# A change to a kernel

A Trainium2 kernel in raw Bass. Each change is traced through the code before it is run; then its result is given, and at the end why.

## The kernel

This version passes the check below. Parts that the changes do not touch are left out, as marked.

~~~python
import itertools
import numpy as np
import concourse.bass as bass
from concourse import mybir
from contextlib import ExitStack
F32 = mybir.dt.float32
F32R = mybir.dt.float32r
I32 = mybir.dt.int32
U32 = mybir.dt.uint32
ALU = mybir.AluOpType
ACT = mybir.ActivationFunctionType
AX = mybir.AxisListType
# ... lines 13 to 20 left out
MONO = [()] + [(a,) for a in range(3)] + list(itertools.combinations_with_replacement(range(3), 2)) \
    + list(itertools.combinations_with_replacement(range(3), 3))
# ... lines 23 to 77 left out
class Stage:
    def __init__(self, old):
        self.old, self.stack, self.all = old, ExitStack(), []
    def enter_context(self, semaphore):
        self.all.append(self.stack.enter_context(semaphore))
        return self.all[-1]
    def clear_old(self, pool):
        for s in self.old.all if self.old else ():
# ... lines 86 to 91 left out
def token_mixer_and_attention(nc, keep, A, h, ident, W4, st, w1, wr, row):
    ctx = ExitStack()
    with ctx:
        def sb(name, shape, dt=F32):
            return ctx.enter_context(nc.sbuf_tensor(name, shape, dt))
        def sem(name):
            return keep.enter_context(nc.semaphore(name))
# ... lines 99 to 134 left out
        S = sb("S", [128, L])
# ... lines 136 to 156 left out
        ps = [ctx.enter_context(nc.psum_tensor(f"psA{i}", [128, 512], F32)) for i in range(8)]
# ... lines 158 to 175 left out
        block = ctx.enter_context(nc.Block())
        @block.sync
        def _(sp):
# ... lines 179 to 211 left out
        def _(pool):
            pool.memset(ident[:], 0.0).then_inc(s_g, 1)
            pool.wait_ge(s_g, 1)
            pool.affine_select(out=ident[:], in_=ident[:], compare_op=ALU.not_equal, fill=1.0, base=0,
# ... lines 216 to 248 left out
            pool.tensor_tensor(diag[:], ident[0:D, 0:D].unsqueeze(1).broadcast_to([D, 12, D]),
# ... lines 250 to 264 left out
        def _(pe):
            pe.wait_ge(s_x, 16 * B)
            pe.wait_ge(s_id, 1)
            for c in range(CH):
                for j in range(B // 2):
                    g = c * (B // 2) + j
                    last = nc.tensor.transpose(ps[g // 4][0:P, (g % 4) * 128:(g % 4 + 1) * 128],
                                               xd[:, j, c * P:(c + 1) * P], ident[:])
# ... lines 273 to 275 left out
            nc.tensor.transpose(ps[5][0:17, 0:D], statC[:], ident[0:D, 0:D])
            pe.wait_ge(s_rep, 1)
            for c in range(CH):
                last = nc.tensor.transpose(ps[3 + c // 4][:, (c % 4) * P:(c % 4 + 1) * P],
                                           statT[:, c].rearrange("p j s -> p (j s)"), ident[0:P, 0:P])
# ... lines 281 to 324 left out
            for c in range(CH):
                last = nc.tensor.transpose(ps[c // 4][:, (c % 4) * P:(c % 4 + 1) * P],
                                           phi[:, c, :, :].rearrange("p b s -> p (b s)"), ident[0:P, 0:P])
# ... lines 328 to 334 left out
            for b in range(B):
# ... lines 336 to 341 left out
                for i in range(3):
                    bank = (2, 3, 6)[i]
                    for k in range(2):
                        last = nc.tensor.matmul(ps[bank][0:NR, 0:E], vu[:, k, b, i, :], wv[:, k, :],
# ... lines 346 to 368 left out
            for t in range(NT + 2):
# ... lines 370 to 377 left out
                if 1 <= t <= NT:
# ... lines 379 to 382 left out
                    for k in range(2):
                        last = nc.tensor.transpose(ps[6 + u % 2][0:96, k * P:(k + 1) * P],
                                                   yn[:, u % 2, 96 * k:96 * k + 96], ident[0:P, 0:P])
# ... lines 386 to 398 left out
        def _(act):
            link = Chain(act, s_a)
            act.wait_ge(s_id, 1)
            nc.scalar.activation(rden[0:1, 0, 0:1], ident[0:1, 0:1], ACT.Sqrt)
# ... lines 403 to 483 left out
        def _(dve):
# ... lines 485 to 653 left out
class Moe:
    def __init__(self, name, top, width, gated):
        self.name, self.top, self.width, self.gated = name, top, width, gated
        self.tiles = (NT * P * top - NE) // SLOT + NE
        self.turns = (self.tiles - 2) // RING
        self.rest = self.tiles - RING * self.turns
# ... lines 660 to 670 left out
def moe(nc, keep, A, h, ident, cfg, out, st=None, w1=None, wr=None, row=None, room=None, share=None, Y=None,
        s_back=None, mv=None, rstd=None, X=None):
    name, top, S, turns, rest = cfg.name, cfg.top, cfg.tiles, cfg.turns, cfg.rest
    ctx = ExitStack()
    with ctx:
        def sb(n, shape, dt=F32):
            return ctx.enter_context(nc.sbuf_tensor(f"{name}_{n}", shape, dt))
        def sem(n):
            return keep.enter_context(nc.semaphore(f"{name}_{n}"))
# ... lines 680 to 685 left out
        with ExitStack() as late:
            lane1 = late.enter_context(nc.sbuf_tensor(f"{name}_lane1", [P, top, NT, SLOT], BF16))
            xg = late.enter_context(nc.sbuf_tensor(f"{name}_xg", [SLOT, RING, cfg.wide], F32))
            y = late.enter_context(nc.sbuf_tensor(f"{name}_y", [SLOT, RING, E], F32))
            hres = None if cfg.gated else late.enter_context(nc.sbuf_tensor(f"{name}_hres", [SLOT, RING, E], F32))
# ... lines 691 to 739 left out
        eid = sb("eid", [1, S + 2], I32)
        xB = None if cfg.gated else sb("xB", [128, 2, SLOT], F32R)
        part = None if cfg.gated else sb("part", [P, PARTS, NT], BF16)
        prob = None if cfg.gated else sb("prob", [128, S])
        tile0 = None if cfg.gated else sb("tile0", [P, top, NT, S], BF16)
        with ExitStack() as first:
            xnT = first.enter_context(nc.sbuf_tensor(f"{name}_xnT", [96, 2 * GROUP, 2, P], F32))
            lgT = first.enter_context(nc.sbuf_tensor(f"{name}_lgT", [128, NT // GROUP, P], F32))
            bias_hi, bias_lo = (None if cfg.gated else first.enter_context(
                nc.sbuf_tensor(f"{name}_bias_{x}", [NE, cfg.cols], F32R)) for x in ("hi", "lo"))
        with ExitStack() as early:
            def table(n, shape, dt):
                return early.enter_context(nc.sbuf_tensor(f"{name}_{n}", shape, dt))
            tile0 = table("tile0", [P, top, NT, S], BF16) if cfg.gated else tile0
            tile1 = table("tile1", [P, top, NT, 2, S], BF16)
        xT = sb("xT", [128, 2, 3, SLOT], F32R)
        act_g = sb("act_g", [SLOT, cfg.width]) if cfg.gated else None
        hid = sb("hid", [SLOT, cfg.width])
        with ExitStack() as early:
            tileP = None if cfg.gated else early.enter_context(
                nc.sbuf_tensor(f"{name}_tileP", [P, NT, PARTS, S], BF16))
        hidT = sb("hidT", [128, cfg.width])
        if X is None:
            X = nc.dram_tensor(f"{name}_X", (NTOK, cfg.wide), F32, kind="Internal").ap()
        if Y is None:
            Y = nc.dram_tensor(f"{name}_Y", (top * NTOK + (S + RING) * SLOT, E), F32, kind="Internal").ap()
        psX = ctx.enter_context(nc.psum_tensor(f"{name}_psX", [128, 512], F32))
        psG = [ctx.enter_context(nc.psum_tensor(f"{name}_psG{i}", [128, 2, 512], F32)) for i in range(2)]
# ... lines 768 to 773 stand in the diff
        s_v, s_ln, s_sd, s_n = sem("v"), sem("ln"), sem("sd"), sem("n")
        s_xn, s_na, s_wt = (sem(k) if cfg.gated else None for k in ("xn", "na", "wt"))
        s_rt, s_rc, s_lg, s_ls, s_ex, s_m, s_rank, s_pos = (sem(k) for k in (
            "rt", "rc", "lg", "ls", "ex", "m", "rank", "pos"))
        s_eid, s_num, s_b, s_who = sem("eid"), sem("num"), sem("b"), sem("who")
        s_lt, s_lc = sem("lt"), sem("lc")
        s_col, s_turn = sem("col"), sem("turn")
        s_w1 = {} if cfg.gated else {e: sem(f"w1_{e}") for e in range(LOADED, NE)}
        s_wb, s_wh, s_wl, s_xo = (None if cfg.gated else sem(k) for k in ("wb", "wh", "wl", "xo"))
        s_xh = sem("xh")
        s_xt, s_xc, s_gu, s_sg, s_h, s_ht, s_hc, s_c, s_y = (sem(k) for k in (
            "xt", "xc", "gu", "sg", "h", "ht", "hc", "c", "y"))
        s_part, s_prob, s_b2, s_hr, s_wbr = (None if cfg.gated else sem(k) for k in ("part", "prob", "b2", "hr", "wbr"))
        stored = 16 * len(ROW_PARTS) * (B if cfg.gated else B + 1)
        block = ctx.enter_context(nc.Block())
        @block.sync
        def _(sp):
            if not cfg.gated:
                sp.dma_start(wr[:], A[f"{name}_wr"]).then_inc(s_r, 16)
                sp.dma_start(row[:], A[f"{name}_row"].partition_broadcast(P)).then_inc(s_r, 16)
                sp.dma_start(bias_lo[:].bitcast(F32), A[f"{name}_b1"]).then_inc(s_wb, 16)
                for e in range(LOADED, NE):
                    sp.dma_start(w1[:, e, 1, :].bitcast(F32), A[f"{name}_w1"][0:128, e]).then_inc(s_w1[e], 16)
                    sp.dma_start(w1[0:64, e, 3, :].bitcast(F32), A[f"{name}_w1"][128:E, e]).then_inc(s_w1[e], 16)
            def store(tokens, b, to):
                for ps in ROW_PARTS:
                    sp.dma_start(X[b * L:(b + 1) * L, to:to + E].rearrange("(c p) e -> p c e", p=P)[ps],
                                 tokens[ps, b * CH:(b + 1) * CH, :]).then_inc(s_X, 16)
            if not cfg.gated:
# ... lines 803 to 820 left out
        def _(pool):
# ... lines 822 to 853 left out
            def gather(j, wanted):
# ... lines 855 to 867 left out
            pool.wait_ge(s_X, stored)
            pool.wait_ge(s_pos, 1)
            for j in range(RING):
                gather(j, take[:, j:j + 1])
            pool.wait_ge(s_pos, 2)
            with pool.Fori(0, turns) as i:
                for j in range(RING):
                    if cfg.gated:
                        pool.wait_ge(s_xt, RING * i + (j + 1))
                    else:
                        pool.wait_ge(s_hr, RING * i + (j + 1))
                    pool.wait_ge(s_st[j], 16 * i + 16)
                    pool.tensor_copy(rows[:, j, 0:1], take[:, bass.ds(RING * i + (RING + j), 1)]).then_inc(s_col, 1)
                    pool.tensor_copy(rows[:, j, 1:2], give[:, bass.ds(RING * i + j, 1)]).then_inc(s_col, 1)
                    pool.wait_ge(s_col, 2 * RING * i + (2 * j + 2))
                    pool.sem_inc(s_turn, 1)
                    gather(j, rows[:, j, 0:1])
                    pool.wait_ge(s_y, RING * i + (j + 2))
                    pool.sem_inc(s_turn, 1)
                    scatter(j)
            for j in range(rest):
                pool.wait_ge(s_st[j], 16 * (turns + 1))
            pool.tensor_copy(rows[:, 0:rest, 1], give[:, RING * turns:S]).then_inc(s_col, 1)
            pool.wait_ge(s_col, 2 * RING * turns + 1)
            for j in range(rest):
                pool.wait_ge(s_y, RING * turns + j + 2)
                scatter(j)
            for j in range(RING):
                pool.wait_ge(s_in[j], 16 * (turns + 1))
# ... lines 897 to 902 stand in the diff
                    if t >= GROUP:
                        pe.wait_ge(s_rc, t - GROUP + 1)
                    for k in range(2):
                        last = nc.tensor.transpose(psG[t % 2][0:96, t // 2 % 2, k * P:(k + 1) * P],
                                                   xn[:, t, 96 * k:96 * k + 96], ident[0:P, 0:P])
                    last.then_inc(s_rt, 1)
            def logits(g):
                pe.wait_ge(s_rc, GROUP * g + GROUP)
                if g == 0 and not cfg.gated:
                    pe.wait_ge(s_r, 32)
                if g >= 2:
                    pe.wait_ge(s_lc, g - 1)
                for k in range(2):
                    for z in range(GROUP):
                        last = nc.tensor.matmul((psY, psX)[g % 2][32 * z:32 * z + 32, 0:P], wr[:, k, :],
                                                xnT[:, GROUP * (g % 2) + z, k, :], start=(k == 0), stop=(k == 1))
                last.then_inc(s_lt, 1)
            def logits_back(g):
# ... lines 921 to 926 stand in the diff
                    logits(g - 1)
                if g >= 2:
                    logits_back(g - 2)
# ... lines 930 to 944 stand in the diff
                    last = nc.tensor.matmul(psY[:, 0:2 * S], lane1[:, k, t, :],
                                            tile1[:, k, t, :, :].rearrange("p n s -> p (n s)"),
                                            start=(k == 0 and t == 0), stop=(k == top - 1 and t == NT - 1))
            last.then_inc(s_rank, 1)
            def to_columns(buf):
                nc.tensor.transpose(psX[:, 0:SLOT], xg[:, buf, 0:128], ident[:])
                last = nc.tensor.transpose(psX[0:64, SLOT:2 * SLOT], xg[:, buf, 128:E], ident[:])
                last.then_inc(s_xt, 1)
            def first_products(buf, e, order=FIRST):
                half = cfg.cols // 2
                for g in range(2):
                    for x, (m, k) in enumerate(order):
                        if order is ROUNDED_FIRST and k == 1 and g == 0:
                            pe.wait_ge(s_wl, NE)
                        tokens, rows_ = xT[:, buf, m, :], 128
                        if k == 3 and not cfg.gated:
                            tokens, rows_ = xB[0:BLO + 1, buf, :], BLO + 1
                        last = nc.tensor.matmul(psG[buf][:, g, 0:half], tokens,
                                                w1[0:rows_, bass.ds(e, 1), k, g * half:(g + 1) * half].rearrange(
                                                    "d o f -> d (o f)"),
                                                start=(x == 0), stop=(x == len(FIRST) - 1))
                    last.then_inc(s_gu, 1)
            def probabilities():
                pe.wait_ge(s_part, 1)
                for t in range(NT):
                    last = nc.tensor.matmul(psY[:, 256:256 + PARTS * S], lane1[:, 0, t, :],
                                            tileP[:, t, :, :].rearrange("p n s -> p (n s)"),
# ... lines 972 to 977 stand in the diff
                to_columns(j)
            pe.wait_ge(s_xc, 1)
            pe.wait_ge(s_eid, 1)
            if cfg.gated:
                pe.wait_ge(s_w, 16 * NE)
            else:
                pe.wait_ge(s_wbr, 32)
                pe.wait_ge(s_wh, NE)
                pe.wait_ge(s_xo, 1)
            pe.sem_inc(s_ht, 1)
            pe.sem_inc(s_c, 1)
            owner = [nc.tensor.alloc_register(f"{name}_owner{j}") for j in range(2)]
# ... lines 990 to 995 stand in the diff
                for j in range(count):
                    if j < ahead:
                        pe.wait_ge(s_in[(j + 2) % RING], 16 * i + 16 * (1 + (j + 2) // RING))
                        pe.wait_ge(s_xc, RING * i + (j + 2))
                        to_columns((j + 2) % RING)
                    pe.wait_ge(s_h, RING * i + (j + 2))
                    pe.wait_ge(s_hc, RING * i + (j + 1))
                    for k in range(cfg.kc):
                        last = nc.tensor.transpose(psH[:, k // 3, (k % 3) * 128:(k % 3 + 1) * 128],
                                                   hid[:, k * 128:(k + 1) * 128], ident[:])
                    last.then_inc(s_ht, 1)
                    here = nc.tensor.snap(owner[j % 2], min_val=0, max_val=NE - 1)
                    if j < ahead + 1:
                        nc.tensor.reg_load(owner[1 - j % 2], eid[0:1, bass.ds(RING * i + (j + 1), 1)])
                        pe.wait_ge(s_xc, RING * i + (j + 2))
                        first_products(1 - j % 2, nc.tensor.snap(owner[1 - j % 2], min_val=0, max_val=NE - 1))
                    pe.wait_ge(s_hc, RING * i + (j + 2))
                    pe.wait_ge(s_y, RING * i + (j + 1))
                    for k in range(cfg.kc):
                        last = nc.tensor.matmul(psY[:, 0:E], hidT[:, k * 128:(k + 1) * 128],
                                                w2[:, bass.ds(here, 1), k, :].rearrange("f o e -> f (o e)"),
                                                start=(k == 0), stop=(k == cfg.kc - 1))
                    last.then_inc(s_c, 1)
            with pe.Fori(0, turns) as i:
                turn(i, RING, RING)
            turn(turns, rest, rest - 2)
        @block.scalar
        def _(act):
# ... lines 1024 to 1030 left out
            if cfg.gated:
# ... lines 1032 to 1037 left out
                nc.scalar.activation(warm[:], ident[0:1, 0:1], ACT.Exp)
# ... lines 1039 to 1044 left out
            def turned(t):
# ... lines 1046 to 1053 left out
            for t in range(NT):
                turned(t)
# ... lines 1056 to 1060 left out
                else:
# ... lines 1062 to 1066 left out
                    if t == CH - 1:
                        roots(B - 1)
                        act.sem_inc(s_wh, 1)
                        nc.scalar.activation(warm[:], ident[0:1, 0:1], ACT.Exp)
# ... lines 1071 to 1075 left out
            nc.scalar.activation(warm[:], ident[0:1, 0:1], ACT.Silu if cfg.gated else ACT.Gelu)
# ... lines 1077 to 1110 left out
        def _(dve):
# ... lines 1112 to 1185 left out
            for bank, lo, hi in ((psH[0:P, 0], 0, 4 * GROUP), (psY[0:P], 4 * GROUP, NT)):
                lps = bank[:, 0:32 * (hi - lo)].rearrange("p (t x) -> p t x", x=32)[:, :, 0:NE]
# ... lines 1188 to 1272 left out
            if top == 2:
                second = big[:].rearrange("p e t -> p (e t)")[:, 0:S]
                link(v.tensor_scalar(second, who[:, 2, :], float(NTOK), -float(NTOK), ALU.is_gt, ALU.mult))
                link(v.tensor_tensor(who[:, 2, :], who[:, 2, :], second, ALU.add))
# ... lines 1277 to 1323 left out
            def hidden_columns(i, j):
                dve.wait_ge(s_ht, RING * i + (j + 2))
                dve.wait_ge(s_c, RING * i + (j + 1))
                v.tensor_copy(hidT[:].rearrange("p (a f) -> p a f", a=nH), psH[:, :, 0:384]).then_inc(s_hc, 1)
# ... lines 1328 to 1449 left out
class Room:
    def __init__(self, nc, sb):
# ... lines 1452 to 1464 left out
        with ExitStack() as early:
            by_column = early.enter_context(nc.sbuf_tensor("a1_by_column", [128, NPR, L], F32))
# ... lines 1467 to 1486 left out
def window_attention(nc, keep, A, h, ident, W4, room, share, Y0, s_back, mv1, rstd1, w11, X1):
    ctx = ExitStack()
    with ctx:
        def sem(n):
            return keep.enter_context(nc.semaphore(f"a1_{n}"))
        (wq, wkv, wp, rqv, rqh, rv, bp, qhi, qlo, khi, klo, work, pairs, outs, turning, vhi, vlo, hn, PT, Phi, Plo, nb, rdb, dcol, oh, ohT, st, rstd, mv_, mean, nmx, mrow, by_column) = room.all
        psS = [ctx.enter_context(nc.psum_tensor(f"a1_S{i}", [128, 2, 512], F32)) for i in range(2)]
        psM = ctx.enter_context(nc.psum_tensor("a1_M", [128, 2, 512], F32))
        psO = ctx.enter_context(nc.psum_tensor("a1_O", [128, 2, 512], F32))
# ... lines 1496 to 1551 left out
        r_banks = (psO[:, 0], psO[:, 1], psS[0][:, 0], psS[0][:, 1])
        t_banks = (psS[1][:, 0], psS[1][:, 1], psM[:, 0], psM[:, 1])
        block = ctx.enter_context(nc.Block())
        @block.sync
        def _(sp):
# ... lines 1557 to 1634 left out
        def _(pool):
# ... lines 1636 to 1690 left out
        def query_tokens(side, g, n, turned):
            if side == "v":
                return pairs[:, :, GRID * g:GRID * g + n]
            if turned:
                lo = NVG * min(g, FULL) + (NVG - 1) * max(g - FULL, 0)
                return by_column[:, :, lo:lo + n]
            return pairs[:, :, g:g + GRID * (n - 1) + 1:GRID]
        def group_tokens(view, side, g, n):
            lo = g * (GRID if side == "v" else NVG)
            return view[:, :, lo:lo + n]
        def grid_rows(view, first, gs, n):
            lo = first + GRID * gs[0]
            return view[:, :, lo:lo + n * len(gs)].rearrange("p h (g n) -> p h g n", n=n)
        def grid_columns(view, first, gs, n):
            return view[:, :, first:first + GRID * n].rearrange("p h (n g) -> p h n g", g=GRID)[
                :, :, :, gs[0]:gs[0] + len(gs)]
        def relative_rows(eng, wait, half, par, copy, done):
            for m, (side, runs) in enumerate(TABLE_SETS):
                wait("table_product", half * NTS + m + 1)
                rows, at = (NVG + 1, RV) if side == "v" else (GRID + 1, RH)
                dst = work[at:at + rows, par::2, :]
                for z, (gs, n) in enumerate(runs):
                    src = t_banks[m % 4][64 * z + 32 * par:64 * z + 32 * par + rows, 0:len(gs) * NPR * n]
                    if side == "v":
                        last = copy(grid_rows(dst, 0, gs, n), src.rearrange("p (g h n) -> p h g n", h=NPR, n=n))
                    else:
                        last = copy(grid_columns(dst, 0, gs, n), src.rearrange("p (g h n) -> p h n g", h=NPR, n=n))
                last.then_inc(sg[done], 1)
            m = NTS - 1
            wait("table_product", half * NTS + m + 1)
            copy(work[RV:RV + NVG + 1, par::2, L - 1], t_banks[m % 4][32 * par:32 * par + NVG + 1, 0:NPR])
            copy(work[RH:RH + GRID + 1, par::2, L - 1], t_banks[m % 4][32 * par:32 * par + GRID + 1, NPR:2 * NPR]
# ... lines 1723 to 1728 stand in the diff
                    wait("tokens_normal", c + 1)
                    at = c % 2 * P
                    nc.tensor.transpose(psM[:, g % 2, at:at + P], nb[:, c, 0:128], ident[0:P, 0:P])
                    last = nc.tensor.transpose(psM[0:64, g % 2, 2 * P + at:3 * P + at], nb[:, c, 128:E],
                                               ident[0:P, 0:P])
                last.then_inc(sg["tokens_turned"], 1)
            def project(weights, pr, a, shift, done):
                lo = a * (HALF - 1) + shift
                for x, (k, m) in enumerate(TERMS):
                    last = nc.tensor.matmul(psM[:, a, 0:HALF2], weights[:, k, pr * 128:pr * 128 + 128],
                                            hn[:, m, lo:lo + HALF2], start=(x == 0), stop=(x == len(TERMS) - 1))
                last.then_inc(sg[done], 1)
            def keys_part(i, half, n):
                wait = waiter(pe, i)
                if n == 0:
                    pe.wait_ge(s_wkv, 64 * i + 32 * half + 16)
                    wait("columns_ready", 3)
                elif n == 4 or n == 5:
                    wait("pairs_ready", half * 6 + n + 1)
                elif n >= 2:
                    wait("khi_ready", half * 6 + n - 1)
                    wait("klo_ready", half * 6 + n - 1)
                project(wkv, n // 2, n % 2, 0, "k_product")
            def queries_part(i, half, n):
                wait = waiter(pe, i)
                if n == 0:
                    pe.wait_ge(s_wq, 32 * i + 16 * (half + 1))
                if n < 2:
                    wait("khi_ready", half * 6 + n + 3)
# ... lines 1758 to 1787 left out
                    last = nc.tensor.matmul(r_banks[0][64 * par:64 * par + 64, 0:NPR], rv[RH:128, 0, :],
                                            work[RH:128, par::2, CLS], start=False, stop=True)
                last.then_inc(sg["rel_product"], 1)
                for m, (gs, n) in enumerate(V_SETS):
                    if m == 3:
                        wait("rel_h_added", half * (NHS + 1) + 1)
                    if m > 3:
                        wait("rel_v_copied", half * NV + m - 3)
                    for a, g in enumerate(gs):
                        for par in range(2):
                            last = nc.tensor.matmul(
                                r_banks[(1 + m) % 4][64 * par:64 * par + 64, a * NPR * n:(a + 1) * NPR * n],
                                rv[0:RH, g + 1, :], group_tokens(work[0:RH, par::2, :], "v", g, n),
                                start=True, stop=True)
                    last.then_inc(sg["rel_product"], 1)
                for m, (gs, n) in enumerate(H_SETS):
                    if m < 4:
                        wait("rel_v_copied", half * NV + NV + m - 3)
                    else:
                        wait("rel_h_added", half * (NHS + 1) + m - 2)
                    for a, g in enumerate(gs):
                        for par in range(2):
                            last = nc.tensor.matmul(
                                r_banks[(1 + NV + m) % 4][64 * par:64 * par + 64, a * NPR * n:(a + 1) * NPR * n],
                                rv[RH:128, g + 1, :], group_tokens(work[RH:128, par::2, :], "h", g, n),
                                start=True, stop=True)
                    last.then_inc(sg["rel_product"], 1)
            def token_values(i, half, c, bank):
                for x, (k, m) in enumerate(TERMS):
# ... lines 1817 to 1823 stand in the diff
                    if m == 2:
                        wait("khi_ready", half * 6 + 6)
                        wait("klo_ready", half * 6 + 6)
                    if m >= 4:
# ... lines 1828 to 1833 stand in the diff
                        if half == 1:
                            wait("pairs_turned", 1)
                        else:
                            waiter(pe, i - 1)("pairs_turned", 2)
                    for a in range(max(len(gs) for gs, n in runs)):
                        for z, (gs, n) in enumerate(runs):
                            if a < len(gs):
                                last = nc.tensor.matmul(
                                    t_banks[m % 4][64 * z:64 * z + 64, a * NPR * n:(a + 1) * NPR * n],
                                    table[:, gs[a] + 1, :], query_tokens(side, gs[a], n, turned), start=True, stop=True)
                    last.then_inc(sg["table_product"], 1)
                    if m == 3:
                        if old is not None:
                            waiter(pe, old[0])("rel_h_added", (old[1] + 1) * (NHS + 1))
                        pe.wait_ge(s_wkv, 64 * i + 32 * half + 32)
                    if m in (3, 4):
                        token_values(i, half, m - 3, psO[:, m - 3])
                m = NTS - 1
                bank_free(m)
                nc.tensor.matmul(t_banks[m % 4][0:64, 0:NPR], rqv[:, 0, :], pairs[:, :, L - 1], start=True, stop=True)
                nc.tensor.matmul(t_banks[m % 4][0:64, NPR:2 * NPR], rqh[:, 0, :], pairs[:, :, L - 1], start=True,
                                 stop=True).then_inc(sg["table_product"], 1)
            def row_scores(wait, u, c, bank):
                for a in range(2):
                    last = nc.tensor.matmul(bank[0:P, a, 0:376], qhi[0:ONE, u % HG, c * P:(c + 1) * P],
                                            khi[0:ONE, u % HG, a * 374:a * 374 + 376], start=True, stop=True)
                last.then_inc(sg["row_scores"], 1)
            def max_to_row(wait, u):
                wait("max_ready", (u + 1) * CH)
                nc.tensor.transpose(psM[0:CH, 0, 384:384 + P], nmx[:, u % 2, :], ident[0:P, 0:P]
                                    ).then_inc(sg["max_turned"], 1)
            def boundary(old, new):
                def later_values(c):
# ... lines 1867 to 1872 left out
                    elif old is not None:
                        waiter(pe, old[0])("h_updated", old[1] * CH + c - 1)
# ... lines 1875 to 1878 left out
                def project_out(c):
                    if old is None:
                        return
                    i, half = old
# ... lines 1883 to 1893 left out
                    for pr in range(NPR):
                        last = nc.tensor.matmul((psS[1], psO)[c > 1][0:P, c % 2, 0:E], outs[:, pr, c * P:(c + 1) * P],
                                                wp[:, pr, :], start=(pr == 0), stop=(pr == NPR - 1))
                    last.then_inc(sg["projected"], 1)
                def first_rows(x):
# ... lines 1899 to 1905 left out
                    if x == 0 and old is not None:
                        waiter(pe, old[0])("rel_h_added", (old[1] + 1) * (NHS + 1))
# ... lines 1908 to 1911 left out
                    row_scores(wait, u0 + x // CH, x % CH, (psS[0], psM)[x % 2])
# ... lines 1913 to 1932 left out
            def words(i, half, last_batch):
# ... lines 1934 to 1949 left out
                def values(u, c):
# ... lines 1951 to 1956 left out
                    for a in range(2):
                        nc.tensor.matmul(psO[:, a, 0:HP], vhi[:, c, u % HG, :], Phi[:, wd % 2, at[a]],
                                         start=(c == 0), stop=False)
                    for a in range(2):
                        nc.tensor.matmul(psO[0:HD, a, 0:HP], vlo[:, c, u % HG, :], Phi[:, wd % 2, at[a]],
                                         start=False, stop=False)
                    wait("exp_rest", wd + 1)
                    for a in range(2):
                        last = nc.tensor.matmul(psO[:, a, 0:HP], vhi[:, c, u % HG, :], Plo[:, wd % 2, at[a]],
# ... lines 1966 to 1971 left out
                for x in range(HG * CH):
                    if x > first:
                        fill(i, half, x, last_batch)
                    if x + 1 < HG * CH:
                        scores(*divmod(u0 * CH + x + 1, CH))
                    mu, mc = divmod(u0 * CH + x + AHEAD, CH)
                    if mu < u0 + HG:
                        if mc == 0:
                            wait("qhi_ready", mu + 1)
                            wait("max_row", mu)
                        wait("max_ready", mu * CH + mc)
                        row_scores(wait, mu, mc, psM)
                    elif x == first:
                        wait("max_row", u0 + HG)
                        fill(i, half, x, last_batch)
                    if x > 0:
                        values(*divmod(u0 * CH + x - 1, CH))
                    if mc == CH - 1 and mu < u0 + HG:
                        max_to_row(wait, mu)
                values(u0 + HG - 1, CH - 1)
            def turn(i, last_batch):
                words(i, 0, last_batch)
                queries_part(i, 1, 4)
                queries_part(i, 1, 5)
                keys_part(i, 1, 4)
                keys_part(i, 1, 5)
                value_tables(i, 0)
                query_tables((i, 0), i, 1)
                boundary((i, 0), (i, 1))
# ... lines 2001 to 2006 stand in the diff
                    queries_part(i + 1, 0, 2)
                    queries_part(i + 1, 0, 3)
                    queries_part(i + 1, 0, 4)
                    queries_part(i + 1, 0, 5)
                    keys_part(i + 1, 0, 4)
                    keys_part(i + 1, 0, 5)
# ... lines 2013 to 2023 stand in the diff
            keys_part(0, 0, 4)
# ... lines 2025 to 2031 stand in the diff
                turn(i, False)
            turn(B - 1, True)
        @block.scalar
        def _(act):
            act.wait_ge(s_ln, 1)
            nc.scalar.activation(rstd[:, 0:CH], rstd[:, 0:CH], ACT.Sqrt).then_inc(s_sd, 1)
            act.wait_ge(s_oh, 32)
            for hh in range(HG):
                nc.scalar.activation(khi[64:128, hh, :], oh, ACT.Copy)
            def copy_tokens(i, g):
                wait = waiter(act, i)
                wait("tokens_turned", g + 1)
                at = slice(2 * g * P, 2 * (g + 1) * P)
                if g == 0:
                    nc.scalar.activation(hn[:, 0, L:L + 1], psM[:, 0, 0:1], ACT.Copy)
                    nc.scalar.activation(hn[0:64, 2, L:L + 1], psM[0:64, 0, 2 * P:2 * P + 1], ACT.Copy)
                nc.scalar.activation(hn[:, 0, at], psM[:, g % 2, 0:2 * P], ACT.Copy)
                nc.scalar.activation(hn[0:64, 2, at], psM[0:64, g % 2, 2 * P:4 * P], ACT.Copy
                                     ).then_inc(sg["columns_rounded"], 1)
            def keys_part(i, half, n):
                waiter(act, i)("k_product", half * 6 + n + 1)
                pr, a = n // 2, n % 2
                for par in range(2):
                    last = nc.scalar.activation(khi[0:64, 2 * pr + par, a * HALF:(a + 1) * HALF],
                                                psM[64 * par:64 * par + 64, a, a:a + HALF], ACT.Copy)
                last.then_inc(sg["khi_ready"], 1)
            def queries_part(i, half, n):
                waiter(act, i)("q_product", half * 6 + n + 1)
                pr, a = n // 2, n % 2
                nc.scalar.activation(pairs[:, pr, a * HALF:(a + 1) * HALF], psM[:, a, a:a + HALF], ACT.Copy
# ... lines 2062 to 2091 left out
            def boundary(old, new):
                i, half = new
                wait = waiter(act, i)
                if old is not None:
# ... lines 2096 to 2102 left out
                if old is not None:
                    waiter(act, old[0])("out_divided", old[1] * NPR + NPR)
                else:
                    act.wait_ge(s_sum3, 3)
                for x in range(HG):
# ... lines 2108 to 2110 left out
                    nc.scalar.activation(vhi[:, x, :, 0:64],
                                         (psO, psS[1])[x > 1][0:P, x % 2, 0:HG * HD].rearrange(
                                             "p (h d) -> p h d", d=HD), ACT.Copy).then_inc(sg["vhi_ready"], 1)
                    if old is None and x in (1, 2, 3):
# ... lines 2115 to 2118 left out
                    if old is None and x == 4:
                        act.wait_ge(s_ln, 2)
                        nc.scalar.activation(rstd[:, CH:NT], rstd[:, CH:NT], ACT.Sqrt).then_inc(s_sd, 1)
            def words(i, half, last_batch):
                wait = waiter(act, i)
                u0 = half * HG
                def output(u):
                    wait("values_added", (u + 1) * CH)
                    rest = 2 * HP - L
                    if u < u0 + HG - 1:
                        nc.scalar.activation(work[:, u % HG, HP:L], psO[:, 1, rest:HP], ACT.Copy
# ... lines 2130 to 2134 left out
                    nc.scalar.activation(work[0:RH, u % HG, HP:L], psO[0:RH, 1, rest:HP], ACT.Copy)
                    nc.scalar.activation(by_column[:, :, 14:GRID],
                                         psO[RH:128, 1, rest:end].rearrange("p (a b) -> p b a", b=GRID), ACT.Copy)
                    nc.scalar.activation(by_column[:, 0:FULL + 1, GRID], psO[RH:128, 1, end:HP], ACT.Copy
# ... lines 2139 to 2216 left out
        def _(dve):
# ... lines 2218 to 2255 left out
            def split_tokens(i, g):
                waiter(dve, i)("columns_rounded", g + 1)
                at = slice(2 * g * P, 2 * (g + 1) * P)
                if g == 0:
                    v.tensor_tensor(hn[:, 1, L:L + 1], psM[:, 0, 0:1], hn[:, 0, L:L + 1].bitcast(F32), ALU.subtract)
                    v.tensor_tensor(hn[64:128, 2, L:L + 1], psM[0:64, 0, 2 * P:2 * P + 1],
                                    hn[0:64, 2, L:L + 1].bitcast(F32), ALU.subtract)
                v.tensor_tensor(hn[:, 1, at], psM[:, g % 2, 0:2 * P], hn[:, 0, at].bitcast(F32), ALU.subtract)
                v.tensor_tensor(hn[64:128, 2, at], psM[0:64, g % 2, 2 * P:4 * P], hn[0:64, 2, at].bitcast(F32),
# ... lines 2265 to 2269 left out
            def keys_part(i, half, n):
                waiter(dve, i)("khi_ready", half * 6 + n + 1)
                pr, a = n // 2, n % 2
                for par in range(2):
                    to = slice(a * HALF, (a + 1) * HALF)
                    last = v.tensor_tensor(klo[0:64, 2 * pr + par, to], psM[64 * par:64 * par + 64, a, a:a + HALF],
# ... lines 2276 to 2310 left out
            def maxima(i, u, c, bank):
                wait = waiter(dve, i)
                wait("row_scores", u * CH + c + 1)
                v.tensor_reduce(nmx[:, u % 2, c:c + 1], bank[0:P, :, 0:376], AX.XY, ALU.max,
                                negate=True).then_inc(sg["max_ready"], 1)
            def to_row(i, u):
                waiter(dve, i)("max_turned", u + 1)
                v.tensor_copy(mrow[:, u % 2, :], psM[0:CH, 0, 384:384 + P]).then_inc(sg["max_row"], 1)
            def boundary(old, new):
                def values_rest(c):
# ... lines 2321 to 2324 left out
                    v.tensor_tensor(vlo[:, c, :, :],
                                    (psO, psS[1])[c > 1][0:P, c % 2, 0:HG * HD].rearrange("p (h d) -> p h d", d=HD),
                                    vhi[:, c, :, 0:64].bitcast(F32), ALU.subtract).then_inc(sg["vlo_ready"], 1)
                def first_maxima(x):
# ... lines 2329 to 2331 left out
                    maxima(i, half * HG + x // CH, x % CH, (psS[0], psM)[x % 2])
# ... lines 2333 to 2336 left out
                def update(c):
                    if old is None:
                        return
                    i, half = old
# ... lines 2341 to 2347 left out
                    v.tensor_tensor(hc, hc, (psS[1], psO)[c > 1][0:P, c % 2, 0:E], ALU.add).then_inc(sg["h_updated"], 1)
# ... lines 2349 to 2372 left out
                if old is not None:
                    waiter(dve, old[0])("h_updated", (old[1] + 1) * CH)
# ... lines 2375 to 2386 left out
            def words(i, half, last_batch):
                wait = waiter(dve, i)
                u0 = half * HG
                def output(u):
                    wait("values_added", (u + 1) * CH)
                    if u < u0 + HG - 1:
                        v.tensor_copy(work[:, u % HG, 0:HP], psO[:, 0, 0:HP]).then_inc(sg["out_dve"], 1)
                        return
                    v.tensor_copy(work[0:RH, u % HG, 0:HP], psO[0:RH, 0, 0:HP])
                    v.tensor_copy(work[RH:128, u % HG, 0:GRID * NVG].rearrange("p (b a) -> p b a", a=NVG)[:, :, 0:14],
                                  psO[RH:128, 0, 0:HP].rearrange("p (a b) -> p b a", b=GRID)
# ... lines 2398 to 2401 left out
                for x in range(HG * CH):
# ... lines 2403 to 2405 left out
                    if mu < u0 + HG:
                        if mc == 0:
                            dve.wait_ge(s_md[mu % 2], i * (16 * 6) + 16 * (mu // 2))
                        maxima(i, mu, mc, psM)
# ... lines 2410 to 2497 left out
def build(nc, A, out):
    ctx = ExitStack()
    with ctx:
        h = ctx.enter_context(nc.sbuf_tensor("h", [P, NT, E], F32))
        ident = ctx.enter_context(nc.sbuf_tensor("ident", [128, 128], F32))
        late = ctx.enter_context(nc.sbuf_tensor("late", [P, 3 * NT], F32))
# ... lines 2504 to 2506 left out
        with ExitStack() as ahead:
            w11 = ahead.enter_context(nc.sbuf_tensor("m1_w1_ahead", [128, NE, 4, MOE1.cols], F32R))
        with ExitStack() as early:
            s_back = [ctx.enter_context(nc.semaphore(f"back{b}")) for b in range(B)]
            Y0 = nc.dram_tensor("m0_Y", (MOE0.top * NTOK + (MOE0.tiles + RING) * SLOT, E), F32, kind="Internal").ap()
            with ExitStack() as first:
                room = Room(nc, lambda n, shape, dt=F32: first.enter_context(nc.sbuf_tensor(f"a1_{n}", shape, dt)))
            st = early.enter_context(nc.sbuf_tensor("st", [P, NT, 6], F32))
            row0 = early.enter_context(nc.sbuf_tensor("m0_row", [P, E], F32))
            wr0 = early.enter_context(nc.sbuf_tensor("m0_wr", [96, 2, 32], F32))
            with ExitStack() as top:
                below = top.enter_context(nc.sbuf_tensor("below", [128, BELOW], F32))
                w10 = top.enter_context(nc.sbuf_tensor("m0_w1", [128, NE, 4, MOE0.cols], F32R))
            W4 = [nc.dram_tensor(f"a1_w4{k}", (128, 4, NH * HD), F32, kind="Internal").ap() for k in "qkv"]
            first = Stage(None)
            token_mixer_and_attention(nc, first, A, h, ident, W4, st, w10, wr0, row0)
            second = Stage(first)
            moe(nc, second, A, h, ident, MOE0, None, st, w10, wr0, row0, room, share, Y0, s_back)
            first.close()
            third = Stage(second)
            window_attention(nc, third, A, h, ident, W4, room, share, Y0, s_back, mv1, rstd1, w11, X1)
        second.close()
        last = Stage(None)
        moe(nc, last, A, h, ident, MOE1, out, w1=w11, mv=mv1, rstd=rstd1, X=X1)
# ... lines 2531 to 2545 left out
~~~

## The check

Each version is built for the chip and then run in the instruction-level simulator with its race detector on. The run must end, and the outputs must be finite and agree with the reference within bounds. A version can fail by a data race, a semaphore race, a deadlock, NaN or inf, wrong values, a read of memory that it has not written, or a refusal by the build. The simulator fills memory that was never written with NaN and refuses most reads of bytes that still belong to an earlier tile. The race detector takes semaphore waits and drains, with what follows from them, as order. Queue order serves between TensorE's matmuls and transposes, except in the row-tile case below; on another engine it does not order a compute instruction's write after an earlier compute instruction's read, whatever the distance. It also counts as data races, when nothing orders them, two engines on one PSUM bank and 32-partition quadrant, reads included; two matmuls from different row tiles of one tiling mode into one bank and quadrant; and two Pool instructions in which different Q7 cores both read or both write the same 16 partitions, the cores being counted from each operand's start partition. A wait on an engine's compute instruction covers its earlier compute instructions. Most reads of SBUF or PSUM bytes last written under another tensor's name are refused, padding included.

## Change 1, to the kernel above

~~~diff
--- before.py
+++ after.py
@@ -768,6 +768,7 @@
         nH = cfg.width // 384
         psH = ctx.enter_context(nc.psum_tensor(f"{name}_psH", [128, nH, 512], F32))
         psY = ctx.enter_context(nc.psum_tensor(f"{name}_psY", [128, 512], F32))
+        spare = ctx.enter_context(nc.psum_tensor(f"{name}_spare", [128, 512], F32)) if cfg.gated else psH[:, 1]
         s_in = [sem(f"in{j}") for j in range(RING)]
         s_st = [sem(f"st{j}") for j in range(RING)]
         s_w, s_r, s_z, s_X, s_cst = sem("w"), sem("r"), sem("z"), sem("X"), sem("cst")
@@ -897,6 +898,11 @@
                 pool.wait_ge(s_st[j], 16 * (turns + 1 + (j < rest)))
         @block.tensor
         def _(pe):
+            def keep_running(n):
+                for _ in range(n):
+                    nc.tensor.matmul(spare[:, 0:128], ident[:], ident[:], start=True, stop=True)
+            ahead_of = dict(zip(("tiles", "rank", "list", "sums", "gather", "second", "shares"),
+                                (16, 26, 60, 3, 28, 12, 0) if cfg.gated else (6, 18, 44, 3, 26, 8, 12)))
             def turn_tiles(g):
                 for t in range(GROUP * g, GROUP * g + GROUP):
                     pe.wait_ge(s_xn if cfg.gated else s_n, t + 1)
@@ -921,6 +927,7 @@
                 pe.wait_ge(s_lc, g + 1)
                 to = psH[0:P, 0, 128 * g:128 * g + 128] if g < 4 else psY[0:P, 128 * (g - 4):128 * (g - 4) + 128]
                 nc.tensor.transpose(to, lgT[:, g, :], ident[:]).then_inc(s_lg, 1)
+            keep_running(ahead_of["tiles"])
             for g in range(NT // GROUP):
                 turn_tiles(g)
                 if g >= 1:
@@ -930,15 +937,19 @@
             logits(NT // GROUP - 1)
             logits_back(NT // GROUP - 2)
             logits_back(NT // GROUP - 1)
+            keep_running(ahead_of["rank"])
             pe.wait_ge(s_m, 1)
             pe.wait_ge(s_cst, 1)
             mm = msk[:].rearrange("p t e -> p (t e)")
             nc.tensor.matmul(psG[0][0:P, 0, 0:NT * NE], tri[:], mm, start=True, stop=True)
             nc.tensor.matmul(psG[0][:, 1, 0:NT * NE], ones[0:P, 0:128], mm, start=True, stop=True).then_inc(s_rank, 1)
+            keep_running(ahead_of["list"])
             pe.wait_ge(s_who, 1)
             for k in range(top):
                 for t in range(NT):
                     if t % LANES == 0:
+                        if k or t:
+                            keep_running(ahead_of["sums"])
                         pe.wait_ge(s_b, (k * NT + t) // LANES + 1)
                     if k == 0 and cfg.gated:
                         pe.wait_ge(s_wt, t + 1)
@@ -972,6 +983,7 @@
                                             start=(t == 0), stop=(t == NT - 1))
                 last.then_inc(s_prob, 1)
             for j in range(2):
+                keep_running(ahead_of["second" if j else "gather"])
                 pe.wait_ge(s_in[j], 16)
                 if j:
                     pe.wait_ge(s_xc, 1)
@@ -990,6 +1002,7 @@
             nc.tensor.reg_load(owner[0], eid[0:1, 0:1])
             first_products(0, nc.tensor.snap(owner[0], min_val=0, max_val=NE - 1), FIRST if cfg.gated else ROUNDED_FIRST)
             if not cfg.gated:
+                keep_running(ahead_of["shares"])
                 probabilities()
                 pe.wait_ge(s_w, 16 * (NE + 1))
             def turn(i, count, ahead):
@@ -1723,6 +1736,9 @@
                  ).then_inc(sg[done], 1)
         @block.tensor
         def _(pe):
+            def keep_running(n, bank):
+                for _ in range(n):
+                    nc.tensor.matmul(bank[:, 0:128], ident[:], ident[:], start=True, stop=True)
             def turn_tokens(i, g):
                 wait = waiter(pe, i)
                 for c in (2 * g, 2 * g + 1):
@@ -1817,7 +1833,7 @@
                     last = nc.tensor.matmul(bank[0:P, 0:HG * HD], hn[:, m, c * P:(c + 1) * P],
                                             wkv[:, k, :], start=(x == 0), stop=(x == len(TERMS) - 1))
                 last.then_inc(sg["v_product"], 1)
-            def query_tables(old, i, half, turned=True):
+            def query_tables(old, i, half, turned=True, idle=0):
                 wait = waiter(pe, i)
                 wait("pairs_ready", half * 6 + 6)
                 def bank_free(m):
@@ -1828,6 +1844,8 @@
                         wait("table_rows_act", half * NTS + m - 3)
                         wait("table_rows_dve", half * NTS + m - 3)
                 for m, (side, runs) in enumerate(TABLE_SETS):
+                    if m == 4:
+                        keep_running(idle, psO[:, 1])
                     bank_free(m)
                     table = rqv if side == "v" else rqh
                     if m == 3 and turned:
@@ -2001,6 +2019,7 @@
                 words(i, 1, last_batch)
                 if last_batch:
                     value_tables(i, 1)
+                    keep_running(10, psM[:, 1])
                     boundary((i, 1), None)
                 else:
                     queries_part(i + 1, 0, 1)
@@ -2013,11 +2032,16 @@
                     value_tables(i, 1)
                     query_tables((i, 1), i + 1, 0)
                     boundary((i, 1), (i + 1, 0))
+            keep_running(52, psO[:, 1])
             turn_tokens(0, 0)
             turn_tokens(0, 1)
+            keep_running(14, psO[:, 1])
             waiter(pe, 0)("columns_ready", 1)
             turn_tokens(0, 2)
+            keep_running(7, psO[:, 1])
             for n in range(4):
+                if n == 2:
+                    keep_running(16, psO[:, 1])
                 keys_part(0, 0, n)
             for n in range(6):
                 queries_part(0, 0, n)
@@ -2025,7 +2049,7 @@
             keys_part(0, 0, 5)
             pe.wait_ge(s_w, 16 * 3)
             pe.wait_ge(s_oz, 1)
-            query_tables(None, 0, 0, False)
+            query_tables(None, 0, 0, False, 12)
             boundary(None, (0, 0))
             pe.wait_ge(s_og, 1)
             with pe.Fori(0, B - 1) as i:
~~~

### Trace

1. Hunks in order.
 - `spare`: a new PSUM tensor [128,512] when gated, else the view `psH[:, 1]`.
 - MoE PE queue: `keep_running(n)` writes `spare[:, 0:128]` and reads `ident`; `ahead_of` maps seven names to counts.
 - Calls at "tiles", "rank", "list", "sums" (inside the psY rank loop), "gather"/"second" and "shares".
 - Window attention PE queue: `keep_running(n, bank)`.
 - `query_tables` gains `idle=0` and calls it at m == 4 on `psO[:, 1]`.
 - Last batch: 10 matmuls on `psM[:, 1]` before the last boundary.
 - Prologue: 52, 14, 7 and 16 matmuls on `psO[:, 1]`, and `idle` 12 on the first `query_tables`.
 - No semaphore is touched and no wait is removed.

2. Does PSUM still fit? One [128,512] F32 tensor is 2048 bytes per partition, one bank. The MoE has psX 1, psG 2 x 2 = 4, psH nH, psY 1, so 6 + nH. The width comes from `half = cfg.cols // 2` written to `psG[buf][:, g, 0:half]`, with half ≤ 512, and `psH[:, k // 3, ...]` requires kc = 3·nH. The passing kernel fits 8 banks, so nH ≤ 2. In the gated case two projections share the columns: if cols is 2·width and cols ≤ 1024, then width ≤ 512 and nH = 1, giving 6 + 1 + 1 = 8 banks. In the other case `psH[:, 1]` needs nH = 2, which is 6 + 2 = 8 with no new tensor. The config constants are left out. The printed shapes and the author's choice of branch agree with 384 and 768, but the exact widths are not shown.

3. Are the operands legal? `ident` is [128,128] F32 in SBUF. Each matmul has K = 128, M = 128, N = 128, and an output of 512 bytes in one bank as fp32. The moving and stationary views are the same tensor, both only read. `spare` in one case is a tensor and in the other a view sliced again, like `bank[0:P, 0:HG * HD]` on `psO[:, m - 3]`. That form is in use already.

4. Who writes `ident`? `pool.memset(ident[:], 0.0)` and then `affine_select` on all of `ident[:]`, in the first block. It is allocated in `build`'s outer context, so its name and bytes live through all stages. The mixer's PE already waits `s_id` and uses the whole `ident[:]`. Both users here are in later blocks; printed writers of `ident` stop with the first block. ACT's `warm` activations only read it. No NaN enters, and nothing reads the dummy products in any case.

5. Ungated MoE: who else touches bank `psH[:, 1]` before the turns? The PE code is printed in full across the hunks.
 - `logits_back` goes to `psH[0:P, 0, 128g..]` for g < 4, else to psY. Largest column is 3·128+128 = 512, inside bank 0.
 - The DVE reader is `psH[0:P, 0]`, also bank 0. So the 6 "tiles" and 18 "rank" matmuls hit another bank.
 - "list" (44), "sums" (3 each), "gather" (26), "second" (8) and "shares" (12): the rank sums are in psG[0] and psY, columns in psX, products in psG, probabilities in `psY[:, 256:...]`. None is psH.
 - First real use is turn i=0, j=0: transposes into `psH[:, k // 3, ...]`. All dummies precede them in the PE queue, and TensorE matmuls complete in program order by the Trainium skill's TensorE page.
 - DVE's first `hidden_columns` read at i=0, j=0 waits `s_ht` ≥ 2. One count is `pe.sem_inc(s_ht, 1)`, the other the last transpose's increment. Could the bare `sem_inc` let DVE in early? It gives 1 only, so the second count must come from the transpose, behind the dummies. Ordered. A later turn, i=1, repeats with no dummies.
 
6. "sums" lies inside an open accumulation group in psY: `start=(k == 0 and t == 0)`, stop at the end. Does a `start=True` elsewhere clear its bits? The PSUM page of the Trainium skill makes the zero region the output's 2 KiB bank on the written quadrants; `spare` is a different bank in both configs. At k = 0, t = 0 the call is skipped, at k = 0, t = LANES it runs 3 times, and the last call is before the last LANES group. psY keeps its sum. The `probabilities` group starts after its 12 dummies, and `first_products` is closed before them.

7. Gated MoE: `spare` has no reader and no other writer. Its physical bank may have belonged to the preceding stage. The MoE is a separate `nc.Block()`, and the original kernel's first writes to reused banks rely on the same boundary. The implementation of the boundary is left out. In the old code `turn_tiles` first waited `s_n` or `s_xn`, while the dummy waits nothing, so this start rests on the block boundary itself. The mixer and MoE blocks each end by context exit before the next block is entered, with engines joined at the end of a block as far as the structure shows.

8. Window attention prologue. The 52 matmuls write psO bank 1 at once. `turn_tokens` writes psM with g % 2; `copy_tokens` and `split_tokens` read psM; `keys_part` and `queries_part` use `psM[:, a]`. So the 14, 7 and 16 (before n == 2) collide with none of them. PSUM bank conflicts go by bank and quadrant; psO and psM are distinct two-bank tensors.

9. `query_tables(None, 0, 0, False, 12)`: t_banks are psS[1] and psM. m=3 runs `token_values(.., 0, psO[:, 0])`. At m=4 come 12 dummies on `psO[:, 1]`, then `token_values(.., 1, psO[:, 1])` with start at x == 0. Could ACT be reading? After the m=3 product ACT may copy `psO[0:P, 0]`, x=0, bank 0. For x=1 its copy follows the second product, whose increment comes after the dummies. Is any real psO[:, 1] data destroyed? The first write of it is that token_values call, later in the queue. Other calls pass idle 0, so `range(0)` emits nothing, also inside `pe.Fori`.

10. Last batch: `value_tables(i, 1)` then 10 on `psM[:, 1]`. Last users of psM in `words`: `row_scores(wait, mu, mc, psM)` writes both banks, and `maxima` reads `bank[0:P, :, 0:376]`, both banks. Is DVE's last read ordered? At mu = u0+HG-1, mc = CH-1, `max_to_row` runs `wait("max_ready", (u + 1) * CH)` on PE, which covers all of that half's maxima. DVE's `to_row` reads `psM[0:CH, 0, ...]`, bank 0, and does not meet bank 1. `value_tables` writes r_banks, psO and psS[0]. Table-row copies out of psM came before these `row_scores`. 

11. Does `fill` in the last batch's second half leave a psM reader? Its body is left out. It takes `last_batch`, and its continuation `queries_part(i + 1, 0, 1)` stands only in the else branch, so there is no next half to project here. The boundary with new = None has projections into psS[1] and psO, both read by `update`. Nothing needed is in psM[:, 1].

12. Row tiles: the dummies use all 128 rows. The products in r_banks reach psO[:, 1] later, in a different tiling mode and as ordinary queue successors. No wait or count moved, so neither deadlock nor semaphore race has an entry. The dict has seven names and seven numbers in both branches, and every key used exists.

13. Weighing: no fault was found. The riskiest new access is the last batch's `psM[:, 1]` write against DVE's maxima, closed by `wait("max_ready", (u + 1) * CH)` in `max_to_row`. Remaining doubt lies in the left-out `fill`, the widths and the unprinted readers of `psH[:, 1]`. The forecast is that the version should pass.

Verdict before the run: it passes the check (chance of passing: 90 in 100).

### Result

The version passed the check. It also gave the right result on a Trainium2 chip.

## Why change 1 passed

A near version failed with a data race:

~~~text
PsumBankConflict: PSUM bank conflict (core 0): PE WRITE(a1_M) and the earlier Activation READ(a1_M) both use PSUM bank 5, partitions 0-31, and nothing orders them: the earlier instruction is Activation instruction #371 and engine PE is only synchronized with Activation instructions through #370.
Prior Instruction I-8409 : ACT Activation wait:S[a1_table_product]>=4 out=[dt.float32@a1_work_set+436032:[[4542, 28], [1514, 3], [27, 28], [1, 6]]] in=[dt.float32@a1_M_set+512:[[1024, 28], [1, 84], [84, 6]], 0, 1, 0] func=ActivationFunctionType.Copy 
[cut]
~~~

From that version to this one:

~~~diff
--- before.py
+++ after.py
@@ -2051,5 +2051,4 @@
             pe.wait_ge(s_oz, 1)
             query_tables(None, 0, 0, False, 12)
-            keep_running(4, psM[:, 1])
             boundary(None, (0, 0))
             pe.wait_ge(s_og, 1)
~~~

The changed region could most easily break where `keep_running` writes a PSUM bank that ACT or DVE still reads, since the dummy matmuls wait on nothing themselves. During `query_tables(None, 0, 0, False, 12)`, `t_banks` covers both banks of psS[1] and of psM, and `t_banks[3]` is `psM[:, 1]`. The 12 idle matmuls go to `psO[:, 1]` instead. Its first real product is `token_values(i, half, m - 3, psO[:, m - 3])` at m == 4, later in the same queue, so no reader can be active.

The near version added `keep_running(4, psM[:, 1])` straight after that call. Its message names the pair: a PE write of a1_M against Activation #371, which waits `S[a1_table_product]>=4` and reads `a1_M_set+512`, bank 1 of psM. That is the copy of table set m = 3. `bank_free` waits only for counts of m - 3, and PE was ordered only through #370. Without the line, that early write does not exist.

The other psM dummies, `keep_running(10, psM[:, 1])` in the last batch, follow `wait("max_ready", (u + 1) * CH)` in `max_to_row`, which covers DVE's last maxima.

The rule, from the message and the PSUM skill page: two engines on one bank and 32-partition quadrant need an order, reads included.

The trace in hindsight. The forecast was right. Step 9 decided the idle matmuls in `query_tables`, and step 10 the last-batch psM write. Step 2 rested on widths that are not printed; the build and run settle that eight banks suffice. Step 7 rested on the unprinted block boundary, and step 11 guessed at `fill`; the pass settles for the simulator, and the chip result agrees, that no conflicting access showed there. Step 10 stated without a quoted wait that the table-row copies came before the row scores. The trace did not ask what a psM write placed right after the first `query_tables` would meet, which is the near version's fault. It named no second fault.

To carry over. When filler matmuls are added to keep TensorE busy, list for each call the last read or write of its target bank by ScalarE and by VectorE, and find the wait or the block boundary already passed that covers it; a bank only TensorE has used so far, and that holds no open group or product still to be read, needs none, the row-tile case apart.
